# A change to a kernel

A Trainium2 kernel in Tile for eight cores. Each change is traced through the code before it is run; then its result is given, and at the end why.

## The inputs

From the reference program:

~~~python
kernel_name = 'mk_audio_tower_d1_tok_audfeat512_r4_913191'
~~~

The reference program's inputs, by name, type and shape, before any split over the cores:

~~~text
x: bfloat16 [16, 32, 750]
L0_tok_W_ve: bfloat16 [128, 32]
L0_tok_b_ve: bfloat16 [128]
L0_tok_W_lin: bfloat16 [128, 128]
L0_tok_b_lin: bfloat16 [128]
L0_attn_wq: bfloat16 [128, 128]
L0_attn_bq: bfloat16 [128]
L0_attn_wk: bfloat16 [128, 128]
L0_attn_bk: bfloat16 [128]
L0_attn_wv: bfloat16 [128, 128]
L0_attn_bv: bfloat16 [128]
L0_attn_wg: bfloat16 [128, 128]
L0_attn_bg: bfloat16 [128]
L0_ffn_Wr: bfloat16 [128, 8]
L0_ffn_W1: bfloat16 [8, 128, 512]
L0_ffn_b1: bfloat16 [8, 512]
L0_ffn_W2: bfloat16 [8, 512, 128]
L0_ffn_b2: bfloat16 [8, 128]
~~~

## The kernel

This version passes the check below.

~~~python
import numpy as np
import ml_dtypes
import concourse.bass as bass
from concourse import mybir
from concourse.libnrt import PhysicalAddress, logical_to_physical_core_id
from concourse.kernels.custom_comms.operand import get_peer_info
from concourse.kernels.custom_comms.mesh import tile_mesh_allgather_device, tile_mesh_alltoall_device
F32 = mybir.dt.float32
BF = mybir.dt.bfloat16
A = mybir.ActivationFunctionType
OP = mybir.AluOpType
X = mybir.AxisListType.X
GROUPS = [list(range(8))]
NB, T, E, H = 2, 750, 128, 8
C = 125
NCH = 6
NT = 12
CAP = 1024
SLOT = 64
def input_shard_spec():
    return {"x": (("core_a", "core_b", "hbm"), None, None)}
LIM = 11.5
GRID = [0.0, 0.6, 1.0, 1.3, 1.6, 2.0, 2.8]
COARSE, FINE = 2, 5
def _search_consts():
    e = np.array([-LIM] + GRID + [LIM])
    w = np.diff(e)
    steps = [(j + 1) * 8.0 ** -(k + 1) for k in range(COARSE + FINE) for j in range(7)]
    row = np.concatenate([GRID, w[:7], [-LIM], w[1:] - w[:-1], [w[0]], [CAP - 0.5] * 4, [2 * CAP - 1 - 8 * NT * C] * 3, [CAP - 0.5] * 7, steps])
    return np.tile(row, (128, 1)).astype(np.float32)
def _consts():
    gam = 1.0 - 2.0 ** (-5.0 - np.arange(H, dtype=np.float64))
    t = np.arange(T)
    hd = np.repeat(np.arange(H), 16)
    g = gam[hd]
    q = 0.25 * g[:, None] ** (-t[None, :].astype(np.float64))
    qt = np.zeros((128, 2, T))
    qt[hd % 2 == 0, 0] = q[hd % 2 == 0]
    qt[hd % 2 == 1, 1] = q[hd % 2 == 1]
    vt = np.zeros((128, NCH, 128))
    for n in range(NCH):
        vt[:C, n] = g[None, :] ** (n * C + np.arange(C)[:, None])
    eye = np.eye(128)
    cen = eye - 1.0 / 128
    bm = (hd[:, None] == hd[None, :]).astype(np.float64)
    f = np.concatenate([eye, cen, bm], axis=1).astype(np.float32)
    mask = np.zeros((128, C))
    mask[:C] = (np.arange(C)[:, None] >= np.arange(C)[None, :])
    incl = (np.arange(128)[:, None] <= np.arange(C)[None, :])
    iota = np.tile(np.repeat(np.arange(1, SLOT + 1), 2), (128, 1))
    b = np.concatenate([eye, np.full((128, 128), 1.0 / 128), mask, incl, np.ones((128, C)), iota], axis=1).astype(ml_dtypes.bfloat16)
    return f, b, qt.reshape(128, -1).astype(np.float32), vt.reshape(128, -1).astype(np.float32)
def kernel(tc, ins, outs):
    nc = tc.nc
    out = outs[0]
    v, s, p, g = nc.vector, nc.scalar, nc.tensor, nc.gpsimd
    fc, bc_, qtab_np, vtab_np = _consts()
    d_fc = nc.inline_tensor(fc, name="c_f32")
    d_bc = nc.inline_tensor(bc_, name="c_bf16")
    sc_np = _search_consts()
    d_sc = nc.inline_tensor(sc_np, name="c_sc")
    d_qt = nc.inline_tensor(qtab_np, name="c_qt")
    d_vt = nc.inline_tensor(vtab_np, name="c_vt")
    with tc.sbuf_pool(name="cst", bufs=1) as cp, tc.sbuf_pool(name="wk", bufs=2) as wp:
        def ct(shape, dt, name):
            return cp.tile(shape, dt, name=name)
        xs = ct([64, T], BF, "xs")
        nc.sync.dma_start(out=xs[:], in_=ins["x"].rearrange("b c t -> (b c) t"))
        cb = ct([128, 381 + 2 * C + 2 * SLOT], BF, "cb")
        nc.scalar.dma_start(out=cb[:], in_=d_bc[:, :])
        cf = ct([128, 384], F32, "cf")
        nc.scalar.dma_start(out=cf[:], in_=d_fc[:, :])
        wn = ct([128, 5, 128], BF, "wn")
        for i, k in enumerate(["L0_tok_W_lin", "L0_attn_wq", "L0_attn_wk", "L0_attn_wv", "L0_attn_wg"]):
            nc.sync.dma_start(out=wn[:, i, :], in_=ins[k][:, :])
        wve = ct([128, 32], BF, "wve")
        nc.sync.dma_start(out=wve[:], in_=ins["L0_tok_W_ve"][:, :])
        cols = ct([128, 4], BF, "cols")
        for i, k in enumerate(["L0_tok_b_ve", "L0_tok_b_lin", "L0_attn_bq", "L0_attn_bk"]):
            nc.sync.dma_start(out=cols[:, i:i + 1], in_=ins[k].rearrange("(p o) -> p o", o=1))
        wr = ct([128, 8], BF, "wr")
        nc.sync.dma_start(out=wr[:], in_=ins["L0_ffn_Wr"][:, :])
        brow = ct([1, 384], BF, "brow")
        for i, k in enumerate(["L0_attn_bk", "L0_attn_bv", "L0_attn_bg"]):
            nc.sync.dma_start(out=brow[:, i * 128:(i + 1) * 128], in_=ins[k].rearrange("(o p) -> o p", o=1))
        sc = ct([128, sc_np.shape[1]], F32, "sc")
        nc.gpsimd.dma_start(out=sc[:], in_=d_sc[:, :])
        qtab = ct([128, 2, T], F32, "qtab")
        nc.scalar.dma_start(out=qtab[:].rearrange("p a t -> p (a t)"), in_=d_qt[:, :])
        vtab = ct([128, NCH, 128], F32, "vtab")
        nc.scalar.dma_start(out=vtab[:].rearrange("p a t -> p (a t)"), in_=d_vt[:, :])
        w1 = ct([128, 8, 512], BF, "w1")
        w2 = ct([128, 8, 4, 128], BF, "w2")
        for e in range(8):
            nc.scalar.dma_start(out=w1[:, e, :], in_=ins["L0_ffn_W1"][e])
        for e in range(8):
            nc.scalar.dma_start(out=w2[:, e, :, :], in_=ins["L0_ffn_W2"][e].rearrange("(k p) d -> p k d", p=128))
        b1b = ct([128, 8, 4], BF, "b1b")
        for e in range(8):
            nc.gpsimd.dma_start(out=b1b[:, e, :], in_=ins["L0_ffn_b1"][e].rearrange("(k p) -> p k", p=128))
        b2b = ct([128, 8], BF, "b2b")
        nc.gpsimd.dma_start(out=b2b[:], in_=ins["L0_ffn_b2"].rearrange("e d -> d e"))
        every = ct([128, 8, 4, 384], BF, "every")
        g.memset(every[:].rearrange("p r g d -> p (r g d)").bitcast(F32), 0.0)
        identb = cb[:, 0:128]
        onesm = cb[:, 128:256]
        tri = cb[:, 256:381]
        incl = cb[:, 381:381 + C]
        oneb2 = ct([128, 128], BF, "oneb2")
        g.memset(oneb2[:], 1.0)
        oneb = cb[:, 381 + C:381 + 2 * C]
        iota = cb[:, 381 + 2 * C:381 + 2 * C + 2 * SLOT]
        identf = cf[:, 0:128]
        cenf = cf[:, 128:256]
        bmf = cf[:, 256:384]
        ones1 = ct([1, 128], BF, "ones1")
        v.memset(ones1[:], 1.0)
        wvef = ct([128, 2, 65], F32, "wvef")
        blf = ct([128, 65], F32, "blf")
        v.memset(wvef[:], 0.0)
        v.memset(blf[:], 0.0)
        for b in range(2):
            v.tensor_scalar(wvef[:, b, 32 * b:32 * b + 32], wve[:], 0.05, None, OP.mult)
            v.tensor_copy(wvef[:, b, 64:65], cols[:, 0:1])
        v.tensor_copy(blf[:, 64:65], cols[:, 1:2])
        bqk = ct([128, 2], F32, "bqk")
        v.tensor_copy(bqk[:], cols[:, 2:4])
        b1f = ct([128, 8, 4], F32, "b1f")
        g.tensor_copy(b1f[:], b1b[:])
        b2f = ct([128, 8], F32, "b2f")
        g.tensor_copy(b2f[:], b2b[:])
        wlinf = ct([128, 128], F32, "wlinf")
        v.tensor_copy(wlinf[:], wn[:, 0, :])
        wrf = ct([128, 8], F32, "wrf")
        v.tensor_copy(wrf[:], wr[:])
        wlt = ct([128, 256], F32, "wlt")
        w2b = ct([65, 2, 256], F32, "w2b")
        wT = ct([128, 4, 128], BF, "wT")
        wrc = ct([128, 8], F32, "wrc")
        with tc.psum_pool(name="pw", bufs=1) as pp:
            pt = pp.tile([128, 4, 128], BF, name="pt")
            for i in range(4):
                p.transpose(pt[:, i, :], wn[:, 1 + i, :], identb)
            v.tensor_copy(wT[:], pt[:])
            pl = pp.tile([128, 256], F32, name="pl")
            p.matmul(pl[:], lhsT=wlinf[:], rhs=cf[:, 0:256], start=True, stop=True)
            v.tensor_copy(wlt[:], pl[:])
            for b in range(2):
                p2 = pp.tile([65, 256], F32, name=f"p2{b}")
                p.matmul(p2[:], lhsT=wvef[:, b, :], rhs=wlt[:], start=True, stop=False)
                p.matmul(p2[:], lhsT=blf[:], rhs=cf[:, 0:256], start=False, stop=True)
                v.tensor_copy(w2b[:, b, :], p2[:])
            pr = pp.tile([128, 8], F32, name="pr")
            p.matmul(pr[:], lhsT=cenf, rhs=wrf[:], start=True, stop=True)
            v.tensor_copy(wrc[:], pr[:])
            wsq = ct([128, 8], F32, "wsq")
            v.tensor_tensor(wsq[:], wrc[:], wrc[:], OP.mult)
            onesf = ct([128, 128], F32, "onesf")
            g.memset(onesf[:], 1.0)
            pn = pp.tile([128, 8], F32, name="pn")
            p.matmul(pn[:], lhsT=onesf[:], rhs=wsq[:], start=True, stop=True)
            wnrm = ct([128, 8], F32, "wnrm")
            s.activation(wnrm[:], pn[:], A.Ln)
            s.activation(wnrm[:], wnrm[:], A.Exp, scale=0.5)
        d = ct([64, T], F32, "d")
        v.memset(d[:, 0:1], 0.0)
        v.tensor_tensor(d[:, 1:T], xs[:, 1:T], xs[:, 0:T - 1], OP.subtract)
        nine = ct([64, T], F32, "nine")
        g.memset(nine[:], 0.9)
        ini = ct([64, 1], F32, "ini")
        v.tensor_scalar(ini[:], d[:, T - 1:T], 10.0, None, OP.mult)
        sf = ct([64, T], F32, "sf")
        sb = ct([64, T], F32, "sb")
        v.tensor_tensor_scan(sf[:], nine[:], d[:], 0.0, OP.mult, OP.add)
        v.tensor_tensor_scan(sb[:, ::-1], nine[:], d[:, ::-1], ini[:], OP.mult, OP.add)
        sm = ct([65, T], F32, "sm")
        g.memset(sm[64:65, :], 1.0)
        v.tensor_tensor(sm[0:64, :], sf[:], sb[:], OP.add)
        eps = ct([128, 1], F32, "eps")
        v.memset(eps[:], 1e-5)
        xn = ct([128, 2, T], BF, "xn")
        qT = ct([128, 2, 2, T], BF, "qT")
        kT = ct([128, 2, T], BF, "kT")
        with tc.psum_pool(name="pl1", bufs=2) as pp:
            for b in range(2):
                for hf in range(2):
                    sl = slice(375 * hf, 375 * hf + 375)
                    ph = pp.tile([128, 375], F32, name="ph")
                    p.matmul(ph[:], lhsT=w2b[:, b, 128:256], rhs=sm[:, sl], start=True, stop=True)
                    sq = wp.tile([128, 375], BF, name="sq")
                    s.activation(sq[:], ph[:], A.Square)
                    pv = pp.tile([128, 375], F32, name="pv")
                    p.matmul(pv[:], lhsT=onesm, rhs=sq[:], start=True, stop=True)
                    rs = wp.tile([128, 375], F32, name="rs")
                    s.activation(rs[:], pv[:], A.Ln, bias=eps[:])
                    s.activation(rs[:], rs[:], A.Exp, scale=-0.5)
                    v.tensor_tensor(xn[:, b, sl], ph[:], rs[:], OP.mult)
                    pq = pp.tile([128, 375], F32, name="pq")
                    p.matmul(pq[:], lhsT=wT[:, 0, :], rhs=xn[:, b, sl], start=True, stop=True)
                    for eo in range(2):
                        v.scalar_tensor_tensor(qT[:, eo, b, sl], pq[:], bqk[:, 0:1], qtab[:, eo, sl], OP.add, OP.mult)
                    pk = pp.tile([128, 375], F32, name="pk")
                    p.matmul(pk[:], lhsT=wT[:, 1, :], rhs=xn[:, b, sl], start=True, stop=True)
                    s.activation(kT[:, b, sl], pk[:], A.Identity, bias=bqk[:, 1:2])
        kk = ct([128, NCH, 2, 128], BF, "kk")
        vv = ct([128, NCH, 2, 128], BF, "vv")
        gt = ct([128, NCH, 2, 128], F32, "gt")
        with tc.psum_pool(name="pkv", bufs=2) as pp:
            for n in range(NCH):
                pg = pp.tile([128, 2, 512], F32, name="pg")
                for b in range(2):
                    p.matmul(pg[:C, b, 0:384], lhsT=ones1[:, 0:C], rhs=brow[:], start=True, stop=False)
                    p.matmul(pg[:C, b, 0:384], lhsT=xn[:, b, n * C:(n + 1) * C],
                             rhs=wT[:, 1:4, :].rearrange("p a t -> p (a t)"), start=False, stop=True)
                s.copy(kk[:C, n], pg[:C, :, 0:128])
                th = wp.tile([128, 2, 128], F32, name="th")
                s.activation(th[:C], pg[:C, :, 256:384], A.Tanh, scale=0.5)
                v.tensor_tensor(vv[:C, n], pg[:C, :, 128:256], vtab[:C, n:n + 1, :].to_broadcast([C, 2, 128]), OP.mult)
                v.scalar_tensor_tensor(gt[:C, n], th[:C], 1.0, pg[:C, :, 256:384], OP.add, OP.mult)
        h2 = ct([128, NT, 128], F32, "h2")
        st6 = ct([128, NT, 6], F32, "st6")
        mv = ct([128, NT, 2], F32, "mv")
        with tc.psum_pool(name="pst", bufs=1) as pps, tc.psum_pool(name="po", bufs=1) as ppo, \
                tc.psum_pool(name="pkvs", bufs=1) as ppk:
            kvp = ppk.tile([128, 2, 128], F32, name="kvp")
            S = None
            for n in range(NCH - 1, -1, -1):
                cs = slice(n * C, (n + 1) * C)
                sm_t = []
                for gi in range(4):
                    ps = pps.tile([128, 2, 2, C], F32, name=f"ps{gi}")
                    r = slice(32 * gi, 32 * gi + 32)
                    for b in range(2):
                        p.matmul(ps[:C, b], lhsT=kT[r, b, cs], rhs=qT[r, :, b, cs], start=True, stop=True)
                    sT = wp.tile([128, 2, 2, C], BF, name=f"sT{gi}")
                    if gi < 2:
                        v.tensor_tensor(sT[:C].rearrange("p a b c -> p (a b) c"), ps[:C].rearrange("p a b c -> p (a b) c"),
                                        tri[:C].unsqueeze(1).to_broadcast([C, 4, C]), OP.mult)
                    else:
                        s.copy(sT[:C], ps[:C])
                        g.affine_select(sT[:C].rearrange("p a b c -> p (a b) c"), sT[:C].rearrange("p a b c -> p (a b) c"),
                                        pattern=[[0, 4], [-1, C]], compare_op=OP.is_ge, fill=0.0, base=0, channel_multiplier=1)
                    sm_t.append(sT)
                for b in range(2):
                    po = ppo.tile([128, 128], F32, name=f"po{b}")
                    first = True
                    if S is not None:
                        for eo in range(2):
                            p.matmul(po[:C], lhsT=qT[:, eo, b, cs], rhs=S[:, b, :], start=first, stop=False, skip_group_check=True)
                            first = False
                    for h in range(8):
                        p.matmul(po[:C, 16 * h:16 * h + 16], lhsT=sm_t[h // 2][:C, b, h % 2, :], rhs=vv[:C, n, b, 16 * h:16 * h + 16],
                                 start=first, stop=(h == 7), skip_group_check=True)
                        first = False
                    t = b * NCH + n
                    ph = ppo.tile([128, 128], F32, name="ph1")
                    p.matmul(ph[:C], lhsT=sm[:, cs], rhs=w2b[:, b, 0:128], start=True, stop=True)
                    u = wp.tile([128, 128], F32, name="u")
                    v.scalar_tensor_tensor(u[:C], po[:C], 0.5, gt[:C, n, b, :], OP.mult, OP.mult)
                    v.tensor_tensor(h2[:C, t, :], ph[:C], u[:C], OP.add)
                    v.bn_stats(st6[:C, t, :], h2[:C, t, :])
                    v.bn_aggr(mv[:C, t, :], st6[:C, t, :])
                if n > 0:
                    for b in range(2):
                        p.matmul(kvp[:, b, :], lhsT=kk[:C, n, b, :], rhs=vv[:C, n, b, :], start=(n == NCH - 1 and b == 0), stop=(n == 1),
                                 skip_group_check=True)
                    S = wp.tile([128, 2, 128], BF, name="S")
                    v.tensor_tensor(S[:], kvp[:], bmf.unsqueeze(1).to_broadcast([128, 2, 128]), OP.mult)
        lg = ct([128, 8, NT + 1], F32, "lg")
        lgl = lg[:C, :, 0:NT]
        rs2 = ct([128, NT], F32, "rs2")
        xf = ct([128, NT, 128], BF, "xf")
        h2T = ct([128, NT, C], BF, "h2T")
        v.memset(lg[:], -1e30)
        v.tensor_copy(lg[:, :, NT:NT + 1], wnrm[:].unsqueeze(2))
        s.activation(rs2[:C], mv[:C, :, 1], A.Ln, bias=eps[:C])
        s.activation(rs2[:C], rs2[:C], A.Exp, scale=-0.5)
        with tc.psum_pool(name="ptr", bufs=2) as pp:
            plg = pp.tile([128, NT, 8], F32, name="plg", bufs=1)
            for t0 in range(0, NT, 4):
                px = pp.tile([128, 4, C], F32, name="px")
                for k in range(4):
                    p.transpose(px[:, k, :], h2[:C, t0 + k, :], identf[:C, :C])
                hT = wp.tile([128, 4, C], F32, name="hT")
                s.copy(hT[:], px[:])
                g.tensor_copy(h2T[:, t0:t0 + 4, :], hT[:])
                for k in range(4):
                    p.matmul(plg[:C, t0 + k, :], lhsT=hT[:, k, :], rhs=wrc[:], start=True, stop=True)
            v.tensor_tensor(lgl.rearrange("p e t -> p t e"), plg[:C], rs2[:C].unsqueeze(2).to_broadcast([C, NT, 8]), OP.mult)
            for t in range(NT):
                v.tensor_scalar(xf[:C, t, :], h2[:C, t, :], mv[:C, t, 0:1], rs2[:C, t:t + 1], OP.subtract, OP.mult)
        le = ct([128, 8, NT + 1], F32, "le")
        tile_mesh_alltoall_device(tc, le[:], lg[:], replica_groups=GROUPS)
        lev = le[:C, :, 0:NT]
        nrm = le[:, 0, NT:NT + 1]
        lo = ct([128, 1], F32, "lo")
        wid = ct([128, 1], F32, "wid")
        th = ct([128, 7], F32, "th")
        nth = ct([128, 7], F32, "nth")
        nlo = ct([128, 1], F32, "nlo")
        cnt = ct([128, 7], BF, "cnt")
        pas = ct([128, 8], F32, "pas")
        pas2 = ct([128, 8], F32, "pas2")
        num = ct([128, 1], F32, "num")
        gs = ct([128, 16], F32, "gs")
        jst = ct([128, COARSE + FINE, 7], F32, "jst")
        res = ct([128, 2, 4], F32, "res")
        allr = ct([128, 2, 8, 4], F32, "allr")
        v.memset(res[:], 0.0)
        v.memset(pas[:], 1.0)
        cvec = sc[:, 23:30]
        P = ct([128, NT, 4, SLOT, 2], BF, "P")
        Pw = ct([128, NT, 4, SLOT, 2], BF, "Pw")
        PT = ct([128, 4, NT, C], BF, "PT")
        XT = ct([128, 8, 4, SLOT], BF, "XT")
        YT = ct([128, 4, 4, SLOT, 2], BF, "YT")
        Y = ct([128, 4, 4, 128], BF, "Y")
        ob = ct([128, 4, 384], BF, "ob")
        v.memset(ob[:], 0.0)
        wt = ct([128, 8, NT], F32, "wt")
        mk = ct([128, 8, NT], F32, "mk")
        mkb = ct([128, 8, 4, 3], BF, "mkb")
        cmb = ct([128, 8, 4, 3], BF, "cmb")
        wb = ct([128, NT, 8], BF, "wb")
        posm = ct([128, NT, 8], F32, "posm")
        posb = ct([128, NT, 8], BF, "posb")
        cmx = ct([128, 1], F32, "cmx")
        cmi = ct([128, 1], mybir.dt.int32, "cmi")
        with tc.psum_pool(name="pf", bufs=1) as pp, tc.sbuf_pool(name="hp", bufs=2) as hp:
            pq = pp.tile([128, 512], F32, name="pq")
            def count(k, plan):
                for jj, c in enumerate(plan):
                  scr = hp.tile([128, 8, NT], BF, name="scr" + c)
                  with nc.allow_low_precision(reason="integers up to 96 are exact in bfloat16"):
                    if c == "s":
                        s.activation(scr[:C], lev, A.Sign, bias=nth[:C, jj:jj + 1], accum_out=cnt[:C, jj:jj + 1])
                    else:
                        (v if c == "v" else g).tensor_scalar(scr[:C], lev, th[:C, jj:jj + 1], None, OP.is_ge, OP.add, accum_out=cnt[:C, jj:jj + 1])
                pc = pq[:, 8 * (k % 2):8 * (k % 2) + 7]
                p.matmul(pc, lhsT=oneb2[:C], rhs=cnt[:C], start=True, stop=True, skip_group_check=True)
                return pc
            def uniform(k, plan):
                v.tensor_scalar(th[:], jst[:, k], lo[:], None, OP.add)
                if "s" in plan:
                    v.tensor_scalar(nth[:, 4:7], th[:, 4:7], -1.0, None, OP.mult)
                pc = count(k, plan)
                v.scalar_tensor_tensor(pas2[:, 0:7], pc, 1.0, sc[:, 23:30] if "s" in plan else sc[:, 30:37], OP.mult, OP.is_ge, accum_out=num[:])
                v.scalar_tensor_tensor(lo[:], num[:], jst[:, k, 0:1], lo[:], OP.mult, OP.add)
            mx1 = ct([128, 1], F32, "mx1")
            m2 = ct([1, 1], F32, "m2")
            nm = ct([128, 1], F32, "nm")
            ex = ct([128, 8, NT], F32, "ex")
            es = ct([128, 1], F32, "es")
            v.tensor_reduce(mx1[:C], lev, mybir.AxisListType.XY, OP.max)
            p.transpose(pq[0:1, 256:256 + C], mx1[:C, :], identf[:C, :C])
            v.tensor_reduce(m2[:], pq[0:1, 256:256 + C], X, OP.max)
            p.matmul(pq[:, 400:401], lhsT=onesf[0:1, :], rhs=m2[:], start=True, stop=True, skip_group_check=True)
            v.tensor_copy(res[:, 0, 1:2], pq[:, 400:401])
            v.tensor_scalar(nm[:], res[:, 0, 1:2], -1.0, None, OP.mult)
            s.activation(ex[:C], lev, A.Exp, bias=nm[:C], accum_out=es[:C])
            p.matmul(pq[:, 402:403], lhsT=onesf[:C, :], rhs=es[:C], start=True, stop=True, skip_group_check=True)
            v.reciprocal(res[:, 0, 2:3], pq[:, 402:403])
            v.tensor_scalar(th[:], sc[:, 0:7], nrm, None, OP.mult)
            v.tensor_scalar(gs[:], sc[:, 7:23], nrm, None, OP.mult)
            v.tensor_scalar(nth[:], th[:], -1.0, None, OP.mult)
            pc = count(1, "vvvvsss")
            v.tensor_tensor(pas[:, 0:7], pc, cvec, OP.is_ge)
            v.scalar_tensor_tensor(pas2[:], pas[:], 1.0, gs[:, 8:16], OP.mult, OP.mult, accum_out=wid[:])
            v.scalar_tensor_tensor(pas2[:], pas[:], 1.0, gs[:, 0:8], OP.mult, OP.mult, accum_out=lo[:])
            v.tensor_scalar(jst[:].rearrange("p k j -> p (k j)"), sc[:, 37:], wid[:], None, OP.mult)
            for k in range(COARSE):
                uniform(k, "vvvvsss")
            v.tensor_copy(res[:, 0, 0:1], lo[:])
            tile_mesh_allgather_device(tc, allr[:, 0], res[:, 0], "R p f -> S p R f", replica_groups=GROUPS)
            v.tensor_tensor(wt[:C], lgl, allr[:C, 0, :, 1:2].to_broadcast([C, 8, NT]), OP.subtract)
            s.activation(wt[:C], wt[:C], A.Exp)
            v.memset(cmb[:C, :, :, 0:1], 0.0)
            mkv = mkb[:C].rearrange("p e g i -> p e (g i)")
            v.tensor_tensor(mkv, lgl, allr[:C, 0, :, 0:1].to_broadcast([C, 8, NT]), OP.is_ge)
            v.tensor_copy(cmb[:C, :, :, 1:2], mkb[:C, :, :, 0:1])
            v.tensor_tensor(cmb[:C, :, :, 2:3], mkb[:C, :, :, 0:1], mkb[:C, :, :, 1:2], OP.add)
            pos = pq[:, 128:224]
            p.matmul(pos[:C], lhsT=incl[:C], rhs=mkb[:C].rearrange("p e g i -> p (e g i)"), start=True, stop=False, skip_group_check=True)
            p.matmul(pos[:C], lhsT=oneb[:C], rhs=cmb[:C].rearrange("p e g i -> p (e g i)"), start=False, stop=True, skip_group_check=True)
            v.tensor_tensor(posb[:C].rearrange("p t e -> p e t"), pos[:C].rearrange("p (e t) -> p e t", e=8), mkv, OP.mult)
            def pairs(x, t):
                return x[:C, t, :].rearrange("p (j o e) -> p j o e", o=1, e=2).to_broadcast([C, 4, SLOT, 2])
            def gather():
                for gr in range(4):
                    pg = pp.tile([128, 512], F32, name="pg", bufs=3)
                    for i in range(3):
                        t = gr * 3 + i
                        v.tensor_tensor(P[:C, t], iota[:C].rearrange("p (o c e) -> p o c e", o=1, e=2).to_broadcast([C, 4, SLOT, 2]),
                                        pairs(posb, t), OP.is_equal)
                        p.matmul(pg[:], lhsT=xf[:C, t, :], rhs=P[:C, t].rearrange("p j c e -> p (j c e)"), start=(i == 0), stop=(i == 2))
                    s.copy(XT[:, :, gr, :].rearrange("p (j e) c -> p j e c", e=2), pg[:].rearrange("p (j c e) -> p j e c", j=4, e=2))
            def experts():
                for e in range(8):
                    hh = hp.tile([128, 4, 256], BF, name="hh")
                    xe = XT[:, e].rearrange("p g c -> p (g c)")
                    for k in range(4):
                        pu = pp.tile([128, 256], F32, name="pu", bufs=3)
                        p.matmul(pu[:], lhsT=w1[:, e, k * 128:(k + 1) * 128], rhs=xe, start=True, stop=True)
                        s.activation(hh[:, k, :], pu[:], A.Gelu, bias=b1f[:, e, k:k + 1])
                    py = pp.tile([128, 256], F32, name="py")
                    for k in range(4):
                        p.matmul(py[:], lhsT=w2[:, e, k, :], rhs=hh[:, k, :], start=(k == 0), stop=(k == 3))
                    j = e // 2
                    v.tensor_scalar(YT[:, j, :, :, e % 2], py[:].rearrange("p (g c) -> p g c", g=4), b2f[:, e:e + 1], None, OP.add)
                    if e % 2:
                        pyt = pp.tile([128, 512], F32, name="pg", bufs=3)[:].bitcast(BF).rearrange("p (g d) -> p g d", d=128)
                        for gr in range(4):
                            p.transpose(pyt[:, gr, :], YT[:, j, gr].rearrange("p c e -> p (c e)"), identb)
                        v.tensor_copy(Y[:, :, j, :], pyt[:, 0:4])
            def spread():
                for t in range(NT):
                    en = g if t % 3 == 2 else v
                    en.tensor_tensor(Pw[:C, t], P[:C, t], pairs(wb, t), OP.mult)
                    ppt = pp.tile([128, 512], F32, name="pg", bufs=3)[:].bitcast(BF).rearrange("p (g d) -> p g d", d=128)
                    for j in range(4):
                        p.transpose(ppt[:, j, :C], Pw[:C, t, j].rearrange("p c e -> p (c e)"), identb[:C, :C])
                    v.tensor_copy(PT[:, :, t, :], ppt[:, 0:4, :C])
            def combine(first):
                for gr in range(4):
                    po = pp.tile([128, 512], F32, name="pg", bufs=3)
                    for jj in range(3):
                        o = po[:C, 128 * jj:128 * jj + 128]
                        if first:
                            p.matmul(o, lhsT=h2T[:, 3 * gr:3 * gr + 3, :].rearrange("p t c -> p (t c)")[:, jj::3], rhs=identb,
                                     start=True, stop=False, skip_group_check=True)
                        for j in range(4):
                            p.matmul(o, lhsT=PT[:, j, 3 * gr:3 * gr + 3, :].rearrange("p t c -> p (t c)")[:, jj::3], rhs=Y[:, gr, j, :],
                                     start=(j == 0 and not first), stop=(j == 3), skip_group_check=True)
                    if first:
                        v.tensor_copy(ob[:C, gr, :], po[:C, 0:384])
                    else:
                        v.tensor_tensor(ob[:C, gr, :], ob[:C, gr, :], po[:C, 0:384], OP.add)
            gather()
            v.tensor_tensor(wt[:C], wt[:C], allr[:C, 0, :, 2:3].to_broadcast([C, 8, NT]), OP.mult)
            for k in range(COARSE, COARSE + FINE):
                uniform(k, "vvvvvvv")
            v.tensor_copy(res[:, 1, 0:1], lo[:])
            tile_mesh_allgather_device(tc, allr[:, 1], res[:, 1], "R p f -> S p R f", replica_groups=GROUPS)
            v.tensor_tensor(mk[:C], lgl, allr[:C, 1, :, 0:1].to_broadcast([C, 8, NT]), OP.is_ge)
            v.tensor_tensor(wb[:C].rearrange("p t e -> p e t"), wt[:C], mk[:C], OP.mult)
            spread()
            experts()
            combine(True)
        with tc.collective(replica_groups=GROUPS, shared_outs=[every[:]], sems=4) as cc:
            for arm in tc.SwitchCoreId([mybir.EngineType.Pool], n=128):
                r = arm.logical % 8
                if r:
                    q = get_peer_info(arm.pa, PhysicalAddress.from_phys(logical_to_physical_core_id(arm.logical - r)))
                    for gr in range(4):
                        cc.remote_dma(every[:C, r, gr], ob[:C, gr], remote_sem=cc.sems[gr], pid=q.peer_pid,
                                      routing_id=q.peer_routing_id, dma_engine_mask=q.peer_dma_mask)
                else:
                    cc.wait_entry_barrier(synchronizes=[every[:]])
                    for gr in range(4):
                        cc.wait_inc(cc.sems[gr], 80, acquire=[every[:, :, gr]])
        for gr in range(4):
            o = out.rearrange("(r b) (h p q) d -> b h p r (q d)", b=2, h=2, q=3)[gr // 2, gr % 2]
            nc.scalar.dma_start(out=o[:, 0], in_=ob[:C, gr])
            nc.sync.dma_start(out=o[:, 1:8], in_=every[:C, 1:8, gr])
~~~

## The check

Each version is built for the chip and then run in the instruction-level simulator with its race detector on. The run must end, and the outputs must be finite and agree with the reference within bounds. A version can fail by a data race, a semaphore race, a deadlock, NaN or inf, wrong values, a read of memory that it has not written, or a refusal by the build. The simulator fills memory that was never written with NaN and refuses most reads of bytes that still belong to an earlier tile. Tile gives a tile its slot at its first write; tiles of one tag take their slots in the order in which the code first writes them, while other ready work may be reordered; a deadlock over slots is found when the kernel is built.

## Change 1, to the kernel above

~~~diff
--- before.py
+++ after.py
@@ -20,8 +20,8 @@
 def input_shard_spec():
     return {"x": (("core_a", "core_b", "hbm"), None, None)}
 LIM = 11.5
-GRID = [0.0, 0.6, 1.0, 1.3, 1.6, 2.0, 2.8]
-COARSE, FINE = 2, 5
+GRID = [0.3, 0.9, 1.15, 1.35, 1.55, 1.85, 2.4]
+COARSE, FINE = 1, 5
 def _search_consts():
     e = np.array([-LIM] + GRID + [LIM])
     w = np.diff(e)
@@ -346,6 +346,10 @@
                 pc = count(k, plan)
                 v.scalar_tensor_tensor(pas2[:, 0:7], pc, 1.0, sc[:, 23:30] if "s" in plan else sc[:, 30:37], OP.mult, OP.is_ge, accum_out=num[:])
                 v.scalar_tensor_tensor(lo[:], num[:], jst[:, k, 0:1], lo[:], OP.mult, OP.add)
+            v.tensor_scalar(th[:], sc[:, 0:7], nrm, None, OP.mult)
+            v.tensor_scalar(gs[:], sc[:, 7:23], nrm, None, OP.mult)
+            v.tensor_scalar(nth[:], th[:], -1.0, None, OP.mult)
+            pc = count(1, "vvvvsss")
             mx1 = ct([128, 1], F32, "mx1")
             m2 = ct([1, 1], F32, "m2")
             nm = ct([128, 1], F32, "nm")
@@ -353,6 +357,12 @@
             es = ct([128, 1], F32, "es")
             v.tensor_reduce(mx1[:C], lev, mybir.AxisListType.XY, OP.max)
             p.transpose(pq[0:1, 256:256 + C], mx1[:C, :], identf[:C, :C])
+            v.tensor_tensor(pas[:, 0:7], pc, cvec, OP.is_ge)
+            v.scalar_tensor_tensor(pas2[:], pas[:], 1.0, gs[:, 8:16], OP.mult, OP.mult, accum_out=wid[:])
+            v.scalar_tensor_tensor(pas2[:], pas[:], 1.0, gs[:, 0:8], OP.mult, OP.mult, accum_out=lo[:])
+            v.tensor_scalar(jst[:].rearrange("p k j -> p (k j)"), sc[:, 37:], wid[:], None, OP.mult)
+            for k in range(COARSE):
+                uniform(k, "vvvvsss")
             v.tensor_reduce(m2[:], pq[0:1, 256:256 + C], X, OP.max)
             p.matmul(pq[:, 400:401], lhsT=onesf[0:1, :], rhs=m2[:], start=True, stop=True, skip_group_check=True)
             v.tensor_copy(res[:, 0, 1:2], pq[:, 400:401])
@@ -360,20 +370,11 @@
             s.activation(ex[:C], lev, A.Exp, bias=nm[:C], accum_out=es[:C])
             p.matmul(pq[:, 402:403], lhsT=onesf[:C, :], rhs=es[:C], start=True, stop=True, skip_group_check=True)
             v.reciprocal(res[:, 0, 2:3], pq[:, 402:403])
-            v.tensor_scalar(th[:], sc[:, 0:7], nrm, None, OP.mult)
-            v.tensor_scalar(gs[:], sc[:, 7:23], nrm, None, OP.mult)
-            v.tensor_scalar(nth[:], th[:], -1.0, None, OP.mult)
-            pc = count(1, "vvvvsss")
-            v.tensor_tensor(pas[:, 0:7], pc, cvec, OP.is_ge)
-            v.scalar_tensor_tensor(pas2[:], pas[:], 1.0, gs[:, 8:16], OP.mult, OP.mult, accum_out=wid[:])
-            v.scalar_tensor_tensor(pas2[:], pas[:], 1.0, gs[:, 0:8], OP.mult, OP.mult, accum_out=lo[:])
-            v.tensor_scalar(jst[:].rearrange("p k j -> p (k j)"), sc[:, 37:], wid[:], None, OP.mult)
-            for k in range(COARSE):
-                uniform(k, "vvvvsss")
             v.tensor_copy(res[:, 0, 0:1], lo[:])
             tile_mesh_allgather_device(tc, allr[:, 0], res[:, 0], "R p f -> S p R f", replica_groups=GROUPS)
             v.tensor_tensor(wt[:C], lgl, allr[:C, 0, :, 1:2].to_broadcast([C, 8, NT]), OP.subtract)
             s.activation(wt[:C], wt[:C], A.Exp)
+            v.tensor_tensor(wt[:C], wt[:C], allr[:C, 0, :, 2:3].to_broadcast([C, 8, NT]), OP.mult)
             v.memset(cmb[:C, :, :, 0:1], 0.0)
             mkv = mkb[:C].rearrange("p e g i -> p e (g i)")
             v.tensor_tensor(mkv, lgl, allr[:C, 0, :, 0:1].to_broadcast([C, 8, NT]), OP.is_ge)
@@ -390,7 +391,7 @@
                     pg = pp.tile([128, 512], F32, name="pg", bufs=3)
                     for i in range(3):
                         t = gr * 3 + i
-                        v.tensor_tensor(P[:C, t], iota[:C].rearrange("p (o c e) -> p o c e", o=1, e=2).to_broadcast([C, 4, SLOT, 2]),
+                        (g if i == 2 else v).tensor_tensor(P[:C, t], iota[:C].rearrange("p (o c e) -> p o c e", o=1, e=2).to_broadcast([C, 4, SLOT, 2]),
                                         pairs(posb, t), OP.is_equal)
                         p.matmul(pg[:], lhsT=xf[:C, t, :], rhs=P[:C, t].rearrange("p j c e -> p (j c e)"), start=(i == 0), stop=(i == 2))
                     s.copy(XT[:, :, gr, :].rearrange("p (j e) c -> p j e c", e=2), pg[:].rearrange("p (j c e) -> p j e c", j=4, e=2))
@@ -414,7 +415,7 @@
                         v.tensor_copy(Y[:, :, j, :], pyt[:, 0:4])
             def spread():
                 for t in range(NT):
-                    en = g if t % 3 == 2 else v
+                    en = g if t % 2 else v
                     en.tensor_tensor(Pw[:C, t], P[:C, t], pairs(wb, t), OP.mult)
                     ppt = pp.tile([128, 512], F32, name="pg", bufs=3)[:].bitcast(BF).rearrange("p (g d) -> p g d", d=128)
                     for j in range(4):
@@ -435,14 +436,13 @@
                         v.tensor_copy(ob[:C, gr, :], po[:C, 0:384])
                     else:
                         v.tensor_tensor(ob[:C, gr, :], ob[:C, gr, :], po[:C, 0:384], OP.add)
-            gather()
-            v.tensor_tensor(wt[:C], wt[:C], allr[:C, 0, :, 2:3].to_broadcast([C, 8, NT]), OP.mult)
             for k in range(COARSE, COARSE + FINE):
-                uniform(k, "vvvvvvv")
+                uniform(k, "vvvvsss" if k < COARSE + 3 else "vvvvvvv")
             v.tensor_copy(res[:, 1, 0:1], lo[:])
             tile_mesh_allgather_device(tc, allr[:, 1], res[:, 1], "R p f -> S p R f", replica_groups=GROUPS)
             v.tensor_tensor(mk[:C], lgl, allr[:C, 1, :, 0:1].to_broadcast([C, 8, NT]), OP.is_ge)
             v.tensor_tensor(wb[:C].rearrange("p t e -> p e t"), wt[:C], mk[:C], OP.mult)
+            gather()
             spread()
             experts()
             combine(True)
~~~

### Trace

1. Hunks in order.
 - `GRID` gets new edges, and `COARSE` goes 2→1. This alters the contents and width of `sc`, and the shape of `jst`.
 - The grid count, `pas`/`wid`/`lo`/`jst` and the coarse `uniform` move ahead of the softmax statistics. They touch `pq` columns 0:15, 256:381, 400 and 402, all one bank.
 - The multiply of `wt` by `allr[...,2:3]` moves up.
 - `P` for `i == 2` is built on GpSimd.
 - `Pw` alternates `g`/`v`.
 - `gather()` moves after the fine search, and fine rounds k=1..3 use `"vvvvsss"`.

2. Do the constants still line up? The row is 7 grid values (0:7), 7 widths (7:14), -LIM (14), 7 differences (15:22), w[0] (22), four and three limits (23:30), seven limits (30:37), then 6·7 = 42 steps (37:79). `jst` is [128, 6, 7], 42 per partition, equal to `sc[:, 37:]`. Closed. k runs 0, then 1..5, so the last index is 5. `gs[:, 8:16]` with `pas[7] = 1` sums to the width of the chosen bin, and `gs[:, 0:8]` sums to its lower edge.

3. Are the moved reads written first? `nrm` comes from `le`, `jst` needs `wid`, and `uniform(0)` needs `lo`; all precede it. `res[:, 0, 0:1]`, `[1:2]` and `[2:3]` are each written before the first all-gather, so the early `wt` multiply reads a gathered value. `wt` is subtract, Exp, multiply, in that order, and `wb` reads it later. Closed.

4. Does the bank share break `pc`? `count(1)` writes `pq[:, 8:15]`. The transpose then writes `pq[0:1, 256:381]` before `v.tensor_tensor(pas[:, 0:7], pc, ...)`. The PSUM page of the Trainium skill says a starting matmul clears bits, not data, so columns 8:15 keep their sums. Likewise `uniform(0)` writes 0:7 before `m2` reads row 0, columns 256:381, and that data survives. Each of these groups is one start/stop matmul, so none is open when another starts.

5. Can a fine-round matmul fall between the two `pos` matmuls (`start=True, stop=False`, then `stop=True`)? That would clear the bits and lose the first part. In code order both `pos` matmuls precede round k=1, and all write the tile `pq`; TensorE instructions on one bank keep queue order. The fine rounds already followed `pos` in the old code, so their relative order is unaltered. No printed line puts one between.

6. Are the Sign rounds equivalent? `nth[:, 4:7]` is rewritten when `"s" in plan`. A Sign total is 2N − 12000; the limit 2·1024 − 1 − 12000 = −9953 means N ≥ 1023.5. Per-partition sums lie within ±96, exact in bf16. k=4,5 use all-`v` and `sc[:, 30:37]`. `count` on 0:7 and 8:15 alternates, k=0,1,...,5, with a grid count in 8:15 before k=0. Each `pc` feeds `lo`, which feeds the next `th`, so the rounds are serial. Closed.

7. Is the final resolution enough? A bin of 0.2 norms over 8^6 gives about 8e-7 norms. With 12000 tokens and about 1870 per norm near the eight percent tail, about 0.0015 tokens lie in that width. An extra token is unlikely.

8. Does the coarser preselection overflow 64 slots? Selected tokens average 1024/32 = 32 per group of 375. A 0.2 bin over 8 is 0.025 norms, about 47 extra tokens over all 32 groups, 1.5 each. In a 0.6 bin the step is 0.075, about 4 to 5 each. A threshold outside 0.3..2.4 norms would have a step above 1 norm, and many would drop; the inputs' distribution is not printed. The final `lo` never falls below the coarse one, so final tokens stay a subset of the candidates. This remains a possible fault in values, not a certain one.

9. Is `g.tensor_tensor(P..., OP.is_equal)` legal? Its operands `iota`, `posb` and `P` are SBUF bf16 with at most three free dims, and none is PSUM. Both read tiles start at partition 0. The Trainium skill does not list comparison limits for GpSimd. `Pw` on `g` uses the multiply already present with the same shapes.

10. Do slots deadlock after the move? `pq` 1 + `pg` 3 + `pu` 3 + `py` 1 = 8 banks, as before. Gather, spread, experts, combine keep their `pg` order, and each `pg` is evacuated by a copy with no later `pg` needed. `P` is complete before `spread` reads it. Closed.

11. Forecast: a pass. The riskiest new access is reading `pc` after the transpose into its bank, closed by data surviving a bit clear. The residual risk is slot overflow from the single coarse round, giving wrong values.

Verdict before the run: it passes the check (chance of passing: 82 in 100).

### Result

The version was refused by the build.

~~~text
AssertionError: tensor_tensor on nc.gpsimd: is_equal with in0 dt.bfloat16, in1 dt.bfloat16 and out dt.bfloat16 has no Pool-engine datapath: with a floating-point out the Pool engine runs only pow, or add, subtract and mult on floating-point inputs (neuron-cc: NCC_IBIR766 "the Pool engine only supports pow/add/subtract/mult for float TensorTensor", or NCC_IXCG966 / NCC_IXCG083 when in0 is a 32- or 64-bit integer); use nc.vector.tensor_tensor
~~~

## Trying a fix

The build refuses a Pool `tensor_tensor` with `is_equal`, both inputs bf16 and the output bf16. For a floating-point output Pool runs only pow, add, subtract and mult. In `gather()`, `(g if i == 2 else v)` sends the third comparison of each of the four groups to GpSimd: `iota` comes from the BF tile `cb`, and `posb` and `P` are BF tiles. Step 9 checked memory and dimensions but not the operation, so its answer was wrong. That engine choice set off the refusal. The repair must compare on an engine that has the operation. VectorE already builds the same one-hot tile for `i` of 0 and 1, so it takes all three. The other GpSimd `tensor_tensor`, for `Pw`, is a mult of bf16 tiles and may stay, with its new alternation.

~~~diff
--- before.py
+++ after.py
@@ -392,5 +392,5 @@
                     for i in range(3):
                         t = gr * 3 + i
-                        (g if i == 2 else v).tensor_tensor(P[:C, t], iota[:C].rearrange("p (o c e) -> p o c e", o=1, e=2).to_broadcast([C, 4, SLOT, 2]),
+                        v.tensor_tensor(P[:C, t], iota[:C].rearrange("p (o c e) -> p o c e", o=1, e=2).to_broadcast([C, 4, SLOT, 2]),
                                         pairs(posb, t), OP.is_equal)
                         p.matmul(pg[:], lhsT=xf[:C, t, :], rhs=P[:C, t].rearrange("p j c e -> p (j c e)"), start=(i == 0), stop=(i == 2))
~~~

All twelve comparisons now use the engine and form of the passing kernel, so this refusal should go. No tile or bank is added: the total stays at eight banks and the `pg` order is as traced. The refusal came before any run, so a fault in values may still be hidden. The likeliest one is more than 64 candidates in a group after a single coarse round, or a threshold in a wide outer bin. The new grid is dense around the expected tail, which makes that unlikely. Chance of passing: 86 in 100.

The patched version passed the check.

The patched version passed, so the refusal is gone and no second fault showed in this check; it was not run on a chip. The patch cures the fault by giving up one part of the change, the GpSimd share of the `P` comparisons. The new grid, the single coarse round, the moved lines and the alternation of `Pw` stay. They passed only together, so none is proven alone. The pass shows only that no slot overflow pushed the values out of bounds on the inputs checked.

## Why change 1 failed

The rule that decides the case comes from the build's message: a floating-point result on the Pool engine allows a `tensor_tensor` only a few arithmetic operations, and a comparison is not among them. Before the change, `v.tensor_tensor(P[:C, t], ...)` kept every such comparison on VectorE. The `g` branch in `count` shows nothing to the contrary: no printed plan contains "g", and `tensor_scalar` is a different instruction.

On a chip. The build refuses this version, so no program exists and nothing reaches a chip.

The trace in hindsight. Step 9 went wrong. It answered whether `g.tensor_tensor(P..., OP.is_equal)` is legal from the memory space, dtype, dims and start partition, and let the comparison through without settling whether the engine has that operation. Step 11 built on this: its forecast of a pass was wrong, and the risks it named were the read of `pc` and slot overflow, not the engine of the comparison. The printed code showed the risk: every `tensor_tensor` that the kernel before the change gives to `g` is a mult in `spread()`, and every `is_equal` or `is_ge` `tensor_tensor` is on `v`. This was a new pair of engine and operation, and whoever knows the rule could decide it from that line.

Step 8 named slot overflow after a single coarse round as a possible second fault. The patched version keeps the grid and `COARSE = 1` and passed, so no failure from it showed in the run.

Steps 2, 6 and 10 hold on the points that the patched version rests on: 42 steps in `sc[:, 37:]`, a Sign limit of -9953, eight banks.

To carry over. When a change moves a `tensor_tensor` to `nc.gpsimd`, check the operation together with the operand dtypes: with a floating-point out the message allows only pow, or add, subtract and mult on floating-point inputs, so a `tensor_tensor` comparison with such an out stays on the Vector engine.
